# Layer-norm scale-and-shift moved from the vector engine to the scalar engine, with four-deep statistics buffers and a re-spread first half of pass 2

A Trainium2 kernel in raw Bass, reviewed for correctness before it was run.

## The reference

~~~python
import numpy as np
import jax
import jax.numpy as jnp
def _softmax(x, axis=-1):
    return jax.nn.softmax(x, axis=axis)
def _gelu(x):
    return jax.nn.gelu(x, approximate=True)
def _silu(x):
    return jax.nn.silu(x)
def _sigmoid(x):
    return jax.nn.sigmoid(x)
def _layernorm(x, axis=-1, eps=1e-05):
    m = jnp.mean(x, axis=axis, keepdims=True)
    v = jnp.var(x, axis=axis, keepdims=True)
    return (x - m) / jnp.sqrt(v + eps)
def _scatter_add(tgt, idx, src, axis=0):
    return tgt.at[idx].add(src)
def _segment_sum(src, seg, n):
    return jax.ops.segment_sum(src, seg, n)
kernel_name = 'mk_adj_resnorm_d2_adj_r2_0d8848'
def setup_inputs(seed: int=0):
    np.random.seed(seed)
    _w = jnp.asarray
    def _rec_inputs():
        import jax
        import jax.numpy as jnp
        _gk = jax.random.key(seed)
        x = -0.0005207 + 1.001 * jax.random.normal(jax.random.fold_in(_gk, 1), (4096, 128), jnp.float32)
        _a = jax.random.bernoulli(jax.random.fold_in(_gk, 2), 0.00195312, (4096, 4096))
        _a = jnp.logical_or(_a, jnp.swapaxes(_a, -1, -2))
        _a = jnp.logical_or(_a, jnp.eye(4096, dtype=bool))
        _af = _a.astype(jnp.float32)
        _af = _af * jax.random.uniform(jax.random.fold_in(_gk, 3), (4096, 4096), jnp.float32, 0.05, 5.41998)
        adj = _af
        return (x, adj)
    x, adj = _rec_inputs()
    def _L0_gnn_setup():
        import jax, jax.numpy as jnp
        import numpy as np
        N = 4096
        C = 128
        key = jax.random.key(seed)
        k1, k2, k3 = jax.random.split(key, 3)
        x = jax.random.normal(k1, (N, C), dtype=jnp.float32)
        evals = jax.random.uniform(k2, (N,), dtype=jnp.float32)
        evecs = jax.random.normal(k3, (N, N), dtype=jnp.float32)
        t = jnp.ones((1,), dtype=jnp.float32)
        return {'x': x, 'evals': evals, 'evecs': evecs, 't': t}
    _L0_gnn_all = _L0_gnn_setup()
    _L0_gnn_in = {k: v for k, v in _L0_gnn_all.items() if k in ('evals', 't')}
    del _L0_gnn_all
    def _L1_gnn_setup():
        import jax, jax.numpy as jnp
        import numpy as np
        N = 4096
        F_IN = 128
        F_OUT = 128
        key = jax.random.key(seed)
        k1, k2, k3, k4 = jax.random.split(key, 4)
        x = jax.random.normal(k1, (N, F_IN), dtype=jnp.float32)
        adj = jax.random.uniform(k2, (N, N), dtype=jnp.float32)
        bound = 1.0 / np.sqrt(F_IN)
        W = jax.random.uniform(k3, (F_OUT, F_IN), minval=-bound, maxval=bound, dtype=jnp.float32)
        b = jax.random.uniform(k4, (F_OUT,), minval=-bound, maxval=bound, dtype=jnp.float32)
        return {'x': x, 'adj': adj, 'W': W, 'b': b}
    _L1_gnn_all = _L1_gnn_setup()
    _L1_gnn_in = {k: v for k, v in _L1_gnn_all.items() if k in ('W', 'b')}
    del _L1_gnn_all
    return {'x': x, 'adj': adj, 'L0_gnn_evals': _L0_gnn_in['evals'], 'L0_gnn_t': _L0_gnn_in['t'], 'L1_gnn_W': _L1_gnn_in['W'], 'L1_gnn_b': _L1_gnn_in['b']}
def reference(x, adj, L0_gnn_evals, L0_gnn_t, L1_gnn_W, L1_gnn_b):
    import jax
    import jax.numpy as jnp
    def _L0_gnn_ref(x, evals, evecs, t):
        import jax, jax.numpy as jnp
        import numpy as np
        N = 4096
        C = 128
        t_eff = jnp.clip(t[0], 1e-08, None)
        x_spec = jnp.einsum('nk,nc->kc', evecs, x)
        coefs = jnp.exp(-evals * t_eff)[:, None]
        out = jnp.einsum('nk,kc->nc', evecs, coefs * x_spec)
        return out
    def _L1_gnn_ref(x, adj, W, b):
        import jax, jax.numpy as jnp
        import numpy as np
        N = 4096
        F_IN = 128
        F_OUT = 128
        rowsum = adj.sum(axis=1)
        d_inv_sqrt = jnp.power(rowsum, -0.5)
        d_inv_sqrt = jnp.where(jnp.isinf(d_inv_sqrt), 0.0, d_inv_sqrt)
        adj_norm = d_inv_sqrt[:, None] * adj * d_inv_sqrt[None, :]
        h = adj_norm @ x
        return h @ W.T + b
    x = _layernorm(x + _L0_gnn_ref(x, L0_gnn_evals, adj, L0_gnn_t), axis=-1)
    x = _layernorm(x + _L1_gnn_ref(x, adj, L1_gnn_W, L1_gnn_b), axis=-1)
    return x
_drawn_inputs = setup_inputs
def setup_inputs(seed=0):
    import zlib
    import numpy as np
    out = dict(_drawn_inputs(seed))
    spreads = {}
    factors = {}
    for name, (base, spread) in spreads.items():
        noise = np.random.default_rng([zlib.crc32(name.encode()), seed]).standard_normal(out[name].shape)
        drawn = base * np.exp(spread * noise) if base else spread * noise
        out[name] = jnp.asarray(drawn.astype(out[name].dtype))
    for name, factor in factors.items():
        out[name] = (out[name] * factor).astype(out[name].dtype)
    return out
~~~

## The kernel before

This version passed the check below.

~~~python
import concourse.bass as bass
from concourse import mybir
from contextlib import ExitStack
def spectral_gcn_kernel(
    nc: bass.Bass,
    x: bass.AP,
    adj: bass.AP,
    adj_t: bass.AP,
    evals: bass.AP,
    t: bass.AP,
    w_t: bass.AP,
    b: bass.AP,
    out: bass.AP,
):
    fp32 = mybir.dt.float32
    fp32r = mybir.dt.float32r
    ALU = mybir.AluOpType
    ACT = mybir.ActivationFunctionType
    P = nc.NUM_PARTITIONS
    N, C = x.shape
    TILES = N // P
    BANKS = 8
    BANK = N // BANKS
    GROUP = BANK // P
    GROUPS = TILES // GROUP
    RAW = 8
    ROUNDS = TILES // RAW
    HALVES = 2
    HALF = N // HALVES
    HALF_BANKS = BANKS // HALVES
    UNITS = TILES * HALVES
    HIGHS = 4
    LOWS = 2
    STAT = GROUP
    EVAC = 2
    TURN_LAG = 2
    SPLITS_AT = (3, 7)
    EPS = 1e-5
    x_v = x.rearrange("(t p) c -> p t c", p=P)
    out_v = out.rearrange("(t p) c -> p t c", p=P)
    ctx = ExitStack()
    with ctx:
        def sb(name, shape, dt=fp32):
            return ctx.enter_context(nc.sbuf_tensor(name, shape, dt))
        def sem(name):
            return ctx.enter_context(nc.semaphore(name))
        raw = [sb(f"raw{s}", [P, N]) for s in range(RAW)]
        high = [sb(f"high{s}", [P, HALF], fp32r) for s in range(HIGHS)]
        low = [sb(f"low{s}", [P, HALF], fp32r) for s in range(LOWS)]
        stat_row = [sb(f"stat_row{s}", [P, C]) for s in range(2)]
        stat_high = [sb(f"stat_high{s}", [P, C], fp32r) for s in range(STAT)]
        stat_low = [sb(f"stat_low{s}", [P, C], fp32r) for s in range(STAT)]
        nodes = sb("nodes", [P, TILES, C])
        evac = [sb(f"evac{s}", [P, BANK]) for s in range(EVAC)]
        identity = sb("identity", [P, P])
        w_t_sb = sb("w_t_sb", [C, C])
        bias_row = sb("bias_row", [P, C])
        evals_sb = sb("evals_sb", [P, TILES])
        t_sb = sb("t_sb", [P, 1])
        t_eff = sb("t_eff", [P, 1])
        decay = sb("decay", [P, TILES])
        coefs = sb("coefs", [P, TILES])
        row_parts = sb("row_parts", [P, TILES, HALVES])
        row_sum = sb("row_sum", [P, TILES])
        row_zero = sb("row_zero", [P, TILES])
        row_safe = sb("row_safe", [P, TILES])
        row_keep = sb("row_keep", [P, TILES])
        row_pow = sb("row_pow", [P, TILES])
        d_inv = sb("d_inv", [P, TILES])
        minus_half = sb("minus_half", [P, TILES])
        stats = sb("stats", [P, 2, GROUP, 6])
        moments = sb("moments", [P, 2, GROUP, 2])
        var_eps = sb("var_eps", [P, 2, GROUP])
        rstd = sb("rstd", [P, 2, GROUP])
        psum = [ctx.enter_context(nc.psum_tensor(f"bank{k}", [P, BANK], fp32)) for k in range(BANKS)]
        x_loaded = sem("x_loaded")
        x_rest_loaded = sem("x_rest_loaded")
        x_back = [sem(f"x_back{s}") for s in range(2)]
        small_loaded = sem("small_loaded")
        weights_loaded = sem("weights_loaded")
        half_loaded = sem("half_loaded")
        raw_loaded = [sem(f"raw_loaded{s}") for s in range(RAW)]
        high_ready = sem("high_ready")
        low_ready = sem("low_ready")
        stat_ready = sem("stat_ready")
        products_done = sem("products_done")
        constants_ready = sem("constants_ready")
        decay_step = sem("decay_step")
        coefs_ready = sem("coefs_ready")
        bank_done = sem("bank_done")
        evacuated = sem("evacuated")
        turned = sem("turned")
        bank_read = sem("bank_read")
        row_step = sem("row_step")
        row_pow_ready = sem("row_pow_ready")
        d_inv_ready = sem("d_inv_ready")
        norm_step = sem("norm_step")
        var_ready = sem("var_ready")
        rstd_ready = sem("rstd_ready")
        normed = sem("normed")
        bias_added = sem("bias_added")
        result_ready = sem("result_ready")
        stored = sem("stored")
        block = ctx.enter_context(nc.Block())
        def first_tile(pas):
            return RAW if pas == 1 else 0
        def turn_order(pas):
            first = first_tile(pas + 1) // GROUP
            return [first] + [k for k in range(BANKS) if k != first]
        def tiles_of(k):
            return slice(k * GROUP, (k + 1) * GROUP)
        def loop(engine, start, end, tiles, body):
            with engine.Fori(start, end) as i:
                for m in range(tiles):
                    body(i, m, i * tiles + m)
        def peeled(start, end, tiles, body):
            for j in range(start, end):
                body(j // tiles, j % tiles, j)
        @block.sync
        def _(sp):
            def load(source, pas, m, j, row):
                sp.wait_ge(low_ready, (j + (pas * TILES - RAW + 1)) * HALVES)
                sp.dma_start(raw[m][:, :], source[bass.ds(row, P), :]).then_inc(raw_loaded[m], 16)
            sp.dma_start(nodes[:, tiles_of(0), :], x_v[:, tiles_of(0), :]).then_inc(x_loaded, 16)
            sp.dma_start(raw[0][:, 0:HALF], adj[0:P, 0:HALF]).then_inc(half_loaded, 16)
            sp.dma_start(raw[0][:, HALF:N], adj[0:P, HALF:N]).then_inc(raw_loaded[0], 16)
            for m in range(1, RAW):
                if m == 3:
                    sp.dma_start(nodes[:, GROUP:TILES, :], x_v[:, GROUP:TILES, :]).then_inc(x_rest_loaded, 16)
                sp.dma_start(raw[m][:, :], adj[m * P:(m + 1) * P, :]).then_inc(raw_loaded[m], 16)
            loop(sp, 1, ROUNDS, RAW, lambda i, m, j: load(adj, 0, m, j, j * P))
            loop(sp, 0, ROUNDS - 1, RAW, lambda i, m, j: load(adj_t, 1, m, j, (j + RAW) * P))
            for m in range(RAW):
                load(adj_t, 1, m, TILES - RAW + m, m * P)
            sp.wait_ge(stat_ready, 2 * TILES)
            retained = slice(0, RAW)
            sp.dma_start(nodes[:, retained, :], x_v[:, retained, :]).then_inc(x_back[0], 16)
            sp.dma_start(nodes[:, RAW:TILES, :], x_v[:, RAW:TILES, :]).then_inc(x_back[1], 16)
            loop(sp, 1, ROUNDS, RAW, lambda i, m, j: load(adj_t, 2, m, j, j * P))
            for k in range(BANKS):
                sp.wait_ge(result_ready, k + 1)
                sp.dma_start(out_v[:, tiles_of(k), :], nodes[:, tiles_of(k), :]).then_inc(stored, 16)
            sp.wait_ge(stored, 16 * BANKS)
        @block.scalar
        def _(act):
            act.dma_start(evals_sb[:, :], evals).then_inc(small_loaded, 16)
            act.dma_start(t_sb[:, :], t.partition_broadcast(P)).then_inc(small_loaded, 16)
            act.dma_start(w_t_sb[:, :], w_t).then_inc(weights_loaded, 16)
            act.dma_start(bias_row[:, :], b.partition_broadcast(P)).then_inc(weights_loaded, 16)
            act.wait_ge(decay_step, 2)
            act.activation(coefs[:, :], decay[:, :], ACT.Exp).then_inc(coefs_ready, 1)
            def split_high(pas, i, m, j):
                very_first = pas == 0 and isinstance(j, int)
                filled = (1, 1 + ROUNDS, 2 * ROUNDS)[pas] + i
                for h in range(HALVES):
                    if very_first and j == 0 and h == 0:
                        act.wait_ge(half_loaded, 16)
                    else:
                        act.wait_ge(raw_loaded[m], 16 * filled)
                    slot = (m * HALVES + h) % HIGHS
                    u = (j + pas * TILES) * HALVES + h
                    if not (very_first and u < HIGHS):
                        act.wait_ge(products_done, u - (HIGHS - 1))
                    piece = raw[m][:, h * HALF:(h + 1) * HALF]
                    if pas == 0:
                        act.activation(high[slot][:, :], piece, ACT.Copy,
                                       accum_out=row_parts[:, bass.ds(j, 1), h]).then_inc(high_ready, 1)
                    else:
                        act.activation(high[slot][:, :], piece, ACT.Copy).then_inc(high_ready, 1)
            def evacuate(pas):
                for n, k in enumerate(turn_order(pas)):
                    c = pas * BANKS + n
                    h, behind = divmod(n, HALF_BANKS)
                    if behind == HALF_BANKS - 1:
                        act.wait_ge(products_done, (pas + 1) * UNITS - HALVES + h + 1)
                    else:
                        act.wait_ge(bank_done, (pas * HALVES + h) * (HALF_BANKS - 1) + behind + 1)
                    if c >= EVAC:
                        act.wait_ge(turned, c - EVAC + 1)
                    act.activation(evac[c % EVAC][:, :], psum[k][:, :], ACT.Copy).then_inc(evacuated, 1)
            peeled(0, RAW, RAW, lambda i, m, j: split_high(0, i, m, j))
            loop(act, 1, ROUNDS, RAW, lambda i, m, j: split_high(0, i, m, j))
            for pas in (1, 2):
                split_high(pas, 0, 0, 0)
                evacuate(pas - 1)
                peeled(1, RAW, RAW, lambda i, m, j: split_high(pas, i, m, j))
                loop(act, 1, ROUNDS, RAW, lambda i, m, j: split_high(pas, i, m, j))
            evacuate(2)
        @block.tensor
        def _(pe):
            def product(k, stationary, part, start=False, stop=False):
                cols = slice((k % HALF_BANKS) * BANK, (k % HALF_BANKS + 1) * BANK)
                return pe.matmul(psum[k][:, :], stationary[:, :], part[:, cols], start=start, stop=stop)
            def products(pas, m, j, first=False):
                pe.wait_ge(stat_ready, j + (pas * TILES + 1))
                for h in range(HALVES):
                    u = (j + pas * TILES) * HALVES + h
                    high_slot, low_slot = (m * HALVES + h) % HIGHS, (m * HALVES + h) % LOWS
                    banks = range(h * HALF_BANKS, (h + 1) * HALF_BANKS)
                    if first and pas:
                        pe.wait_ge(bank_read, (pas - 1) * BANKS + (h + 1) * HALF_BANKS)
                    pe.wait_ge(high_ready, u + 1)
                    for k in banks:
                        product(k, stat_low[m], high[high_slot], start=first)
                    for k in banks:
                        product(k, stat_high[m], high[high_slot])
                    pe.wait_ge(low_ready, u + 1)
                    for k in banks:
                        mm = product(k, stat_high[m], low[low_slot])
                    mm.then_inc(products_done, 1)
            def turn(pas, n):
                k, c = turn_order(pas)[n], pas * BANKS + n
                pe.wait_ge(evacuated, c + 1)
                for m in range(GROUP):
                    cols = slice(m * P, (m + 1) * P)
                    if pas < 2:
                        mm = pe.transpose(psum[k][:, cols], evac[c % EVAC][:, cols], identity[:, :])
                    else:
                        mm = pe.matmul(psum[k][:, cols], evac[c % EVAC][:, cols], w_t_sb[:, :],
                                       start=True, stop=True)
                mm.then_inc(turned, 1)
            def last_products(pas):
                m = GROUP - 1
                pe.wait_ge(stat_ready, (pas + 1) * TILES)
                for n, k in enumerate(turn_order(pas)):
                    h = n // HALF_BANKS
                    high_slot, low_slot = (m * HALVES + h) % HIGHS, (m * HALVES + h) % LOWS
                    u = (pas + 1) * UNITS - HALVES + h
                    if n % HALF_BANKS == 0:
                        pe.wait_ge(high_ready, u + 1)
                    product(k, stat_low[m], high[high_slot])
                    product(k, stat_high[m], high[high_slot])
                    if n % HALF_BANKS == 0:
                        pe.wait_ge(low_ready, u + 1)
                    mm = product(k, stat_high[m], low[low_slot], stop=True)
                    mm.then_inc(products_done if n % HALF_BANKS == HALF_BANKS - 1 else bank_done, 1)
                    if n >= TURN_LAG:
                        turn(pas, n - TURN_LAG)
                for n in range(BANKS - TURN_LAG, BANKS):
                    turn(pas, n)
            pe.wait_ge(constants_ready, 3)
            for pas in range(3):
                if pas == 2:
                    pe.wait_ge(weights_loaded, 32)
                peeled(0, GROUP, GROUP, lambda i, m, j: products(pas, m, j, first=(j == 0)))
                loop(pe, 1, GROUPS - 1, GROUP, lambda i, m, j: products(pas, m, j))
                peeled(TILES - GROUP, TILES - 1, GROUP, lambda i, m, j: products(pas, m, j))
                last_products(pas)
        @block.gpsimd
        def _(pool):
            pool.memset(minus_half[:, :], -0.5).then_inc(constants_ready, 1)
            pool.memset(identity[:, :], 0.0).then_inc(constants_ready, 1)
            pool.wait_ge(constants_ready, 2)
            pool.affine_select(out=identity[:, :], in_=identity[:, :], compare_op=ALU.not_equal, fill=1.0,
                               base=0, pattern=[[-1, P]], channel_multiplier=1)\
                .then_inc(constants_ready, 1)
            def split_stationary(pas, m, j):
                q = j + pas * TILES
                tile = j + first_tile(pas)
                if isinstance(tile, int):
                    tile %= TILES
                rows = nodes[:, bass.ds(tile, 1), :]
                flat = rows.rearrange("p a c -> p (a c)")
                pool.wait_ge(x_loaded, 16)
                if not (isinstance(j, int) and q < STAT):
                    pool.wait_ge(products_done, (q - (STAT - 1)) * HALVES)
                if pas == 2:
                    pool.tensor_tensor(stat_row[m % 2][:, :].unsqueeze(1), rows,
                                       d_inv[:, bass.ds(tile, 1)].unsqueeze(2).broadcast_to([P, 1, C]), ALU.mult)
                    pool.drain()
                    flat = stat_row[m % 2][:, :]
                pool.tensor_copy(stat_high[m][:, :], flat)
                pool.drain()
                pool.tensor_tensor(stat_low[m][:, :], flat, stat_high[m][:, :].bitcast(fp32), ALU.subtract)\
                    .then_inc(stat_ready, 1)
            def rstds(c):
                pool.wait_ge(var_ready, c + 1)
                pool.tensor_scalar(var_eps[:, c % 2, :], moments[:, c % 2, :, 1], EPS, None, ALU.add)
                pool.drain()
                pool.tensor_tensor(rstd[:, c % 2, :], var_eps[:, c % 2, :], minus_half[:, 0:GROUP], ALU.pow)\
                    .then_inc(rstd_ready, 1)
            def add_bias(group):
                pool.drain()
                rows = nodes[:, bass.ds(group * GROUP, GROUP), :]
                pool.tensor_tensor(rows, rows, bias_row[:, :].unsqueeze(1).broadcast_to([P, GROUP, C]), ALU.add)\
                    .then_inc(bias_added, 1)
            pool.wait_ge(x_loaded, 16)
            peeled(0, GROUP, GROUP, lambda i, m, j: split_stationary(0, m, j))
            pool.wait_ge(x_rest_loaded, 16)
            loop(pool, 1, GROUPS, GROUP, lambda i, m, j: split_stationary(0, m, j))
            pool.wait_ge(bank_read, 1)
            peeled(0, GROUP, GROUP, lambda i, m, j: split_stationary(1, m, j))
            pool.wait_ge(bank_read, BANKS)
            loop(pool, 1, GROUPS - RAW // GROUP, GROUP, lambda i, m, j: split_stationary(1, m, j))
            pool.wait_ge(row_step, 4)
            pool.tensor_tensor(row_pow[:, :], row_safe[:, :], minus_half[:, :], ALU.pow).then_inc(row_pow_ready, 1)
            peeled(TILES - RAW, TILES, GROUP, lambda i, m, j: split_stationary(1, m, j))
            pool.wait_ge(d_inv_ready, 1)
            rstds(0)
            pool.wait_ge(normed, 1)
            peeled(0, GROUP, GROUP, lambda i, m, j: split_stationary(2, m, j))
            pool.wait_ge(weights_loaded, 32)
            add_bias(0)
            for k in range(1, BANKS):
                rstds(k)
                pool.wait_ge(normed, k + 1)
                tile = k + GROUP - 1
                split_stationary(2, tile % GROUP, tile)
                if tile % GROUP == GROUP - 1:
                    add_bias(tile // GROUP)
            start = (BANKS + GROUP - 1) // GROUP
            peeled(BANKS + GROUP - 1, (start + 1) * GROUP, GROUP, lambda i, m, j: split_stationary(2, m, j))
            add_bias(start)
            with pool.Fori(start + 1, GROUPS) as i:
                for m in range(GROUP):
                    split_stationary(2, m, i * GROUP + m)
                add_bias(i)
            for k in range(BANKS):
                rstds(BANKS + k)
        @block.vector
        def _(dve):
            dve.wait_ge(small_loaded, 32)
            dve.tensor_scalar(t_eff[:, :], t_sb[:, :], 1e-8, -1.0, ALU.max, ALU.mult).then_inc(decay_step, 1)
            dve.wait_ge(decay_step, 1)
            dve.tensor_scalar(decay[:, :], evals_sb[:, :], t_eff[:, 0:1], None, ALU.mult).then_inc(decay_step, 1)
            def split_low(pas, m, j, h):
                u = (j + pas * TILES) * HALVES + h
                high_slot, low_slot = (m * HALVES + h) % HIGHS, (m * HALVES + h) % LOWS
                dve.wait_ge(high_ready, u + 1)
                if not (isinstance(j, int) and u < LOWS):
                    dve.wait_ge(products_done, u - (LOWS - 1))
                dve.tensor_tensor(low[low_slot][:, :], raw[m][:, h * HALF:(h + 1) * HALF],
                                  high[high_slot][:, :].bitcast(fp32), ALU.subtract).then_inc(low_ready, 1)
            def split_tile(pas, m, j):
                for h in range(HALVES):
                    split_low(pas, m, j, h)
            steps = [0]
            def step_done(instruction):
                instruction.then_inc(norm_step, 1)
                steps[0] += 1
                dve.wait_ge(norm_step, steps[0])
            def row_stats(c, rows):
                s = c % 2
                for m in range(GROUP):
                    last = dve.bn_stats(stats[:, s, m, :], rows[:, m, :])
                step_done(last)
                for m in range(GROUP):
                    last = dve.bn_aggr(moments[:, s, m, :], stats[:, s, m, :])
                last.then_inc(var_ready, 1)
            def normalise(c, rows):
                s = c % 2
                dve.wait_ge(rstd_ready, c + 1)
                for m in range(GROUP):
                    last = dve.tensor_scalar(rows[:, m, :], rows[:, m, :], moments[:, s, m, 0:1],
                                             rstd[:, s, m:m + 1], ALU.subtract, ALU.mult)
                return last
            def bank(k):
                return psum[k][:, :].rearrange("p (m c) -> p m c", m=GROUP)
            def node_rows(k):
                return nodes[:, tiles_of(k), :]
            peeled(0, RAW, RAW, lambda i, m, j: split_tile(0, m, j))
            loop(dve, 1, ROUNDS, RAW, lambda i, m, j: split_tile(0, m, j))
            dve.wait_ge(coefs_ready, 1)
            dve.wait_ge(stat_ready, TILES)
            for n, k in enumerate(turn_order(0)):
                dve.wait_ge(turned, n + 1)
                dve.tensor_tensor(node_rows(k), bank(k),
                                  coefs[:, tiles_of(k)].unsqueeze(2).broadcast_to([P, GROUP, C]), ALU.mult)\
                    .then_inc(bank_read, 1)
                if n in SPLITS_AT:
                    split_low(1, 0, 0, SPLITS_AT.index(n))
            peeled(1, RAW, RAW, lambda i, m, j: split_tile(1, m, j))
            dve.tensor_tensor(row_sum[:, :], row_parts[:, :, 0], row_parts[:, :, 1], ALU.add).then_inc(row_step, 1)
            dve.wait_ge(row_step, 1)
            dve.tensor_scalar(row_zero[:, :], row_sum[:, :], 0.0, None, ALU.is_equal).then_inc(row_step, 1)
            dve.tensor_scalar(row_keep[:, :], row_sum[:, :], 0.0, None, ALU.not_equal).then_inc(row_step, 1)
            dve.wait_ge(row_step, 3)
            dve.tensor_tensor(row_safe[:, :], row_sum[:, :], row_zero[:, :], ALU.add).then_inc(row_step, 1)
            loop(dve, 1, ROUNDS, RAW, lambda i, m, j: split_tile(1, m, j))
            dve.wait_ge(row_pow_ready, 1)
            dve.tensor_tensor(d_inv[:, :], row_pow[:, :], row_keep[:, :], ALU.mult).then_inc(d_inv_ready, 1)
            dve.wait_ge(x_back[0], 16)
            for n, k in enumerate(turn_order(1)):
                if n == RAW // GROUP:
                    dve.wait_ge(x_back[1], 16)
                dve.wait_ge(turned, BANKS + n + 1)
                dve.tensor_tensor(node_rows(k), bank(k), node_rows(k), ALU.add).then_inc(bank_read, 1)
                if n == 0:
                    dve.wait_ge(bank_read, BANKS + 1)
                    row_stats(0, node_rows(0))
                if n == 2:
                    normalise(0, node_rows(0)).then_inc(normed, 1)
                if n in SPLITS_AT:
                    split_low(2, 0, 0, SPLITS_AT.index(n))
            dve.wait_ge(bank_read, 2 * BANKS)
            for j in range(1, BANKS):
                split_low(2, j, j, 0)
                row_stats(j, node_rows(j))
                split_low(2, j, j, 1)
                normalise(j, node_rows(j)).then_inc(normed, 1)
            loop(dve, 1, ROUNDS, RAW, lambda i, m, j: split_tile(2, m, j))
            dve.wait_ge(bias_added, BANKS)
            for k in range(BANKS + 1):
                if k < BANKS:
                    dve.wait_ge(turned, 2 * BANKS + k + 1)
                    for m in range(GROUP):
                        tile = k * GROUP + m
                        last = dve.scalar_tensor_tensor(out=nodes[:, tile, :], in0=bank(k)[:, m, :],
                                                        scalar=d_inv[:, tile:tile + 1], in1=nodes[:, tile, :],
                                                        op0=ALU.mult, op1=ALU.add)
                    step_done(last)
                    row_stats(BANKS + k, node_rows(k))
                if k:
                    normalise(BANKS + k - 1, node_rows(k - 1)).then_inc(result_ready, 1)
def kernel(**inputs):
    import numpy as _np
    import concourse.bacc as _bacc
    from concourse import mybir as _mybir
    from concourse.bass_utils import run_bass_kernel_spmd as _run
    x, adj = _np.asarray(inputs["x"]), _np.asarray(inputs["adj"])
    n, c = x.shape
    partitions = 128
    laid_out = {
        "x": x,
        "adj": adj,
        "adj_t": adj.T,
        "evals": _np.asarray(inputs["L0_gnn_evals"]).reshape(n // partitions, partitions).T,
        "t": _np.asarray(inputs["L0_gnn_t"]),
        "w_t": _np.asarray(inputs["L1_gnn_W"]).T,
        "b": _np.asarray(inputs["L1_gnn_b"]),
    }
    nc = _bacc.Bacc("TRN2", target_bir_lowering=False, num_devices=1)
    arrays, args = {}, []
    for name, a in laid_out.items():
        a = _np.ascontiguousarray(a)
        arrays[f"in_{name}_dram"] = a
        args.append(nc.dram_tensor(f"in_{name}_dram", a.shape, _mybir.dt.from_np(a.dtype), kind="ExternalInput").ap())
    args.append(nc.dram_tensor("out_0_dram", (n, c), _mybir.dt.float32, kind="ExternalOutput").ap())
    spectral_gcn_kernel(nc, *args)
    r = _run(nc, [arrays], core_ids=[0])
    return r.results[0]["out_0_dram"]
~~~

## The change

The vector engine carries the low-part splits as well as both layer norms, so the normalising step moves to the scalar engine as one Identity activation per tile, with `rstd` as scale and `-mean * rstd` as bias. GpSimd now also computes that shift. The statistics buffers grow from two to `NORMS = 4` slots so that the three engines can run further apart. The eight group norms are spread over the first `EARLY = 16` tiles of pass 2, one group for every two tiles, and group 0 stays on the vector engine because pass 2 cannot start without it.

~~~diff
--- before.py
+++ after.py
@@ -32,8 +32,10 @@
     HIGHS = 4
     LOWS = 2
     STAT = GROUP
     EVAC = 2
+    NORMS = 4
+    EARLY = 2 * RAW
     TURN_LAG = 2
     SPLITS_AT = (3, 7)
     EPS = 1e-5
     x_v = x.rearrange("(t p) c -> p t c", p=P)
@@ -67,12 +69,14 @@
         row_keep = sb("row_keep", [P, TILES])
         row_pow = sb("row_pow", [P, TILES])
         d_inv = sb("d_inv", [P, TILES])
         minus_half = sb("minus_half", [P, TILES])
-        stats = sb("stats", [P, 2, GROUP, 6])
-        moments = sb("moments", [P, 2, GROUP, 2])
-        var_eps = sb("var_eps", [P, 2, GROUP])
-        rstd = sb("rstd", [P, 2, GROUP])
+        stats = sb("stats", [P, NORMS, GROUP, 6])
+        moments = sb("moments", [P, NORMS, GROUP, 2])
+        minus_mean = sb("minus_mean", [P, NORMS, GROUP])
+        var_eps = sb("var_eps", [P, NORMS, GROUP])
+        rstd = sb("rstd", [P, NORMS, GROUP])
+        shift = sb("shift", [P, NORMS, GROUP])
         psum = [ctx.enter_context(nc.psum_tensor(f"bank{k}", [P, BANK], fp32)) for k in range(BANKS)]
         x_loaded = sem("x_loaded")
         x_rest_loaded = sem("x_rest_loaded")
         x_back = [sem(f"x_back{s}") for s in range(2)]
@@ -177,16 +181,32 @@
                         act.wait_ge(bank_done, (pas * HALVES + h) * (HALF_BANKS - 1) + behind + 1)
                     if c >= EVAC:
                         act.wait_ge(turned, c - EVAC + 1)
                     act.activation(evac[c % EVAC][:, :], psum[k][:, :], ACT.Copy).then_inc(evacuated, 1)
+            def normalise(c, k):
+                act.wait_ge(rstd_ready, c + 1)
+                for m in range(GROUP):
+                    rows = nodes[:, k * GROUP + m, :]
+                    last = act.activation(rows, rows, ACT.Identity, bias=shift[:, c % NORMS, m:m + 1],
+                                          scale=rstd[:, c % NORMS, m:m + 1])
+                return last
             peeled(0, RAW, RAW, lambda i, m, j: split_high(0, i, m, j))
             loop(act, 1, ROUNDS, RAW, lambda i, m, j: split_high(0, i, m, j))
-            for pas in (1, 2):
-                split_high(pas, 0, 0, 0)
-                evacuate(pas - 1)
-                peeled(1, RAW, RAW, lambda i, m, j: split_high(pas, i, m, j))
-                loop(act, 1, ROUNDS, RAW, lambda i, m, j: split_high(pas, i, m, j))
+            split_high(1, 0, 0, 0)
+            evacuate(0)
+            peeled(1, RAW, RAW, lambda i, m, j: split_high(1, i, m, j))
+            loop(act, 1, ROUNDS, RAW, lambda i, m, j: split_high(1, i, m, j))
+            split_high(2, 0, 0, 0)
+            evacuate(1)
+            for j in range(1, EARLY):
+                split_high(2, j // RAW, j % RAW, j)
+                k, rest = divmod(j, 2)
+                if rest == 0 and k < BANKS:
+                    normalise(k, k).then_inc(normed, 1)
+            loop(act, EARLY // RAW, ROUNDS, RAW, lambda i, m, j: split_high(2, i, m, j))
             evacuate(2)
+            for k in range(BANKS):
+                normalise(BANKS + k, k).then_inc(result_ready, 1)
         @block.tensor
         def _(pe):
             def product(k, stationary, part, start=False, stop=False):
                 cols = slice((k % HALF_BANKS) * BANK, (k % HALF_BANKS + 1) * BANK)
@@ -273,12 +293,20 @@
                 pool.drain()
                 pool.tensor_tensor(stat_low[m][:, :], flat, stat_high[m][:, :].bitcast(fp32), ALU.subtract)\
                     .then_inc(stat_ready, 1)
             def rstds(c):
+                n = c % NORMS
                 pool.wait_ge(var_ready, c + 1)
-                pool.tensor_scalar(var_eps[:, c % 2, :], moments[:, c % 2, :, 1], EPS, None, ALU.add)
+                if c - NORMS >= BANKS:
+                    pool.wait_ge(result_ready, c - NORMS - BANKS + 1)
+                elif c >= NORMS:
+                    pool.wait_ge(normed, c - NORMS + 1)
+                pool.tensor_scalar(minus_mean[:, n, :], moments[:, n, :, 0], -1.0, None, ALU.mult)
+                pool.tensor_scalar(var_eps[:, n, :], moments[:, n, :, 1], EPS, None, ALU.add)
                 pool.drain()
-                pool.tensor_tensor(rstd[:, c % 2, :], var_eps[:, c % 2, :], minus_half[:, 0:GROUP], ALU.pow)\
+                pool.tensor_tensor(rstd[:, n, :], var_eps[:, n, :], minus_half[:, 0:GROUP], ALU.pow)
+                pool.drain()
+                pool.tensor_tensor(shift[:, n, :], minus_mean[:, n, :], rstd[:, n, :], ALU.mult)\
                     .then_inc(rstd_ready, 1)
             def add_bias(group):
                 pool.drain()
                 rows = nodes[:, bass.ds(group * GROUP, GROUP), :]
@@ -296,23 +324,21 @@
             pool.tensor_tensor(row_pow[:, :], row_safe[:, :], minus_half[:, :], ALU.pow).then_inc(row_pow_ready, 1)
             peeled(TILES - RAW, TILES, GROUP, lambda i, m, j: split_stationary(1, m, j))
             pool.wait_ge(d_inv_ready, 1)
             rstds(0)
-            pool.wait_ge(normed, 1)
-            peeled(0, GROUP, GROUP, lambda i, m, j: split_stationary(2, m, j))
-            pool.wait_ge(weights_loaded, 32)
-            add_bias(0)
-            for k in range(1, BANKS):
-                rstds(k)
-                pool.wait_ge(normed, k + 1)
-                tile = k + GROUP - 1
-                split_stationary(2, tile % GROUP, tile)
-                if tile % GROUP == GROUP - 1:
-                    add_bias(tile // GROUP)
-            start = (BANKS + GROUP - 1) // GROUP
-            peeled(BANKS + GROUP - 1, (start + 1) * GROUP, GROUP, lambda i, m, j: split_stationary(2, m, j))
-            add_bias(start)
-            with pool.Fori(start + 1, GROUPS) as i:
+            for j in range(EARLY):
+                if j % GROUP == 0:
+                    pool.wait_ge(normed, j // GROUP + 1)
+                split_stationary(2, j % GROUP, j)
+                k, rest = divmod(j, 2)
+                if rest and k < BANKS and k:
+                    rstds(k)
+                if j % GROUP == GROUP - 1:
+                    if j < GROUP:
+                        pool.wait_ge(weights_loaded, 32)
+                    add_bias(j // GROUP)
+            pool.wait_ge(normed, BANKS)
+            with pool.Fori(EARLY // GROUP, GROUPS) as i:
                 for m in range(GROUP):
                     split_stationary(2, m, i * GROUP + m)
                 add_bias(i)
             for k in range(BANKS):
@@ -339,22 +365,17 @@
                 instruction.then_inc(norm_step, 1)
                 steps[0] += 1
                 dve.wait_ge(norm_step, steps[0])
             def row_stats(c, rows):
-                s = c % 2
+                s = c % NORMS
+                if c >= NORMS:
+                    dve.wait_ge(rstd_ready, c - NORMS + 1)
                 for m in range(GROUP):
                     last = dve.bn_stats(stats[:, s, m, :], rows[:, m, :])
                 step_done(last)
                 for m in range(GROUP):
                     last = dve.bn_aggr(moments[:, s, m, :], stats[:, s, m, :])
                 last.then_inc(var_ready, 1)
-            def normalise(c, rows):
-                s = c % 2
-                dve.wait_ge(rstd_ready, c + 1)
-                for m in range(GROUP):
-                    last = dve.tensor_scalar(rows[:, m, :], rows[:, m, :], moments[:, s, m, 0:1],
-                                             rstd[:, s, m:m + 1], ALU.subtract, ALU.mult)
-                return last
             def bank(k):
                 return psum[k][:, :].rearrange("p (m c) -> p m c", m=GROUP)
             def node_rows(k):
                 return nodes[:, tiles_of(k), :]
@@ -388,31 +409,33 @@
                 if n == 0:
                     dve.wait_ge(bank_read, BANKS + 1)
                     row_stats(0, node_rows(0))
                 if n == 2:
-                    normalise(0, node_rows(0)).then_inc(normed, 1)
+                    dve.wait_ge(rstd_ready, 1)
+                    for m in range(GROUP):
+                        last = dve.tensor_scalar(nodes[:, m, :], nodes[:, m, :], rstd[:, 0, m:m + 1],
+                                                 shift[:, 0, m:m + 1], ALU.mult, ALU.add)
+                    last.then_inc(normed, 1)
                 if n in SPLITS_AT:
                     split_low(2, 0, 0, SPLITS_AT.index(n))
             dve.wait_ge(bank_read, 2 * BANKS)
-            for j in range(1, BANKS):
-                split_low(2, j, j, 0)
-                row_stats(j, node_rows(j))
-                split_low(2, j, j, 1)
-                normalise(j, node_rows(j)).then_inc(normed, 1)
-            loop(dve, 1, ROUNDS, RAW, lambda i, m, j: split_tile(2, m, j))
+            for j in range(1, EARLY):
+                split_low(2, j % RAW, j, 0)
+                k, rest = divmod(j + 1, 2)
+                if rest == 0 and k < BANKS:
+                    row_stats(k, node_rows(k))
+                split_low(2, j % RAW, j, 1)
+            loop(dve, EARLY // RAW, ROUNDS, RAW, lambda i, m, j: split_tile(2, m, j))
             dve.wait_ge(bias_added, BANKS)
-            for k in range(BANKS + 1):
-                if k < BANKS:
-                    dve.wait_ge(turned, 2 * BANKS + k + 1)
-                    for m in range(GROUP):
-                        tile = k * GROUP + m
-                        last = dve.scalar_tensor_tensor(out=nodes[:, tile, :], in0=bank(k)[:, m, :],
-                                                        scalar=d_inv[:, tile:tile + 1], in1=nodes[:, tile, :],
-                                                        op0=ALU.mult, op1=ALU.add)
-                    step_done(last)
-                    row_stats(BANKS + k, node_rows(k))
-                if k:
-                    normalise(BANKS + k - 1, node_rows(k - 1)).then_inc(result_ready, 1)
+            for k in range(BANKS):
+                dve.wait_ge(turned, 2 * BANKS + k + 1)
+                for m in range(GROUP):
+                    tile = k * GROUP + m
+                    last = dve.scalar_tensor_tensor(out=nodes[:, tile, :], in0=bank(k)[:, m, :],
+                                                    scalar=d_inv[:, tile:tile + 1], in1=nodes[:, tile, :],
+                                                    op0=ALU.mult, op1=ALU.add)
+                step_done(last)
+                row_stats(BANKS + k, node_rows(k))
 def kernel(**inputs):
     import numpy as _np
     import concourse.bacc as _bacc
     from concourse import mybir as _mybir
~~~

## The check

The check is the build for the chip, then a run in the instruction-level simulator with its race detector on. The run must end, and the outputs must be finite and agree with the reference within bounds. The ways it can end:

A. it passes
B. a data race: two accesses to the same memory (SBUF, PSUM or DRAM) that nothing orders, a PSUM bank conflict among them
C. a semaphore race: a wait that different increments can meet, or an increment or clear that is not ordered with a wait and can change what the wait sees
D. deadlock or hang: instructions wait on each other for ever, whether the build finds the cycle, the simulator stops, or the run times out
E. NaN or inf turns up in an output or on the way
F. wrong values: finite, but they differ from the reference by more than the check allows
G. a read of memory that was never written or still holds another tile's data, or an access out of bounds
H. the build refuses the kernel: no space, an operand or instruction that the hardware rules do not allow, or a check of the builder such as low-precision accumulation
I. the chip stops the program with an error

## The review, before the run

**Circular waits in pass 2 (the riskiest area).** Three in-order engines now wait on each other.
- Vector runs `row_stats(k)` at j = 2k-1, between the two low splits.
- GpSimd runs `rstds(k)` at j = 2k+1.
- Scalar runs `normalise(k, k)` after `split_high` at j = 2k.

Before `rstds(k)`, GpSimd needs `normed >= k//2 + 1`, which for k ≥ 1 is an earlier norm. It also needs products through tile 2k-3.

`row_stats(k)` follows `split_low` of tile 2k-1, half 0. That needs the first half-product of tile 2k-2 and the high part of tile 2k-1. Scalar issues that high part after `normalise(k-1)` and before `normalise(k)`. The stationary of tile 2k-2 precedes `rstds(k)` on GpSimd. Every dependency points to a smaller k.

- k = 1: GpSimd tiles 0–3 need only `normed >= 1`, which vector supplies at n == 2.
- k = 7: `rstds(7)` at j = 15 waits for `products_done >= 152`, which is tile 11. Scalar issues the high parts through tile 14 before `normalise(7)`, so those of tile 11 do not wait for `rstds(7)`.
- `pool.wait_ge(normed, BANKS)` is met by one vector increment and seven scalar ones (j = 2, 4, …, 14).

**Tail.** `evacuate(2)` depends only on PE, so scalar reaches `normalise(8)`. `rstds(12)` waits for `result_ready >= 1`, and `row_stats(12)` waits for `rstd_ready >= 9`. Neither closes a cycle.

**`normed` has two incrementing engines.** This place deserves the least trust. Vector's increment reaches GpSimd's `wait_ge(normed, 1)`, which precedes `rstds(1)`. That raises `rstd_ready` to 2, and only then can scalar make its first increment. The increments are therefore totally ordered, and no wait can be met by the wrong one.

**Slot reuse with four slots.**
- `moments` and `stats`: `row_stats(c)` waits for `rstd_ready >= c-3`. That means `rstds(c-4)` has finished reading, and so `bn_aggr(c-4)` has finished too.
- `rstd` and `shift`: `rstds(c)` waits for `normed >= c-3` when c is 4–11, and for `result_ready >= c-11` when c is 12–15. Each is the completion of the reader of slot c-4. For c = 4 that reader is vector's `tensor_scalar`, which carries the first `normed` increment.
- `minus_mean` and `var_eps` stay on GpSimd, with drains between producer and consumer.

**`nodes`.** `normalise(k)` writes a group after vector's add and `bn_stats`, ordered through `var_ready` and `rstd_ready`. GpSimd reads a group only after `normed >= j // GROUP + 1`. `add_bias` drains and then follows that group's last stationary. Vector's final reads wait for `bias_added >= 8`. The output DMA waits for `result_ready`, which scalar now raises. Only the last of four activations increments, which suffices because the Trainium skill's PSUM page calls the scalar and vector queues strict FIFO.

**Loop coverage.** Vector and scalar cover tiles 0–15 unrolled, then `loop(…, EARLY // RAW, ROUNDS, …)` covers 16–31. GpSimd covers 0–15, then groups 4–7. `filled = 8 + i` with `i = j // RAW` gives 9 for tiles 8–15, matching the first pass-2 reload. `bias_added` is raised 4 + 4 = 8 times. `norm_step` is counted in Python, outside any hardware loop.

**Operands.** `Identity` takes `[P, 1]` fp32 scale and bias, which the skill's ScalarE page allows, and it lists identity as filler in every table set. The two vector pointer scalars share a dtype, and everything starts at partition 0.

**Space.** The statistics buffers grow from about 320 to 768 bytes per partition. The total is near 209.7 KB, under the roughly 213 KB usable.

**Numerics.** `x*rstd - mean*rstd` replaces `(x-mean)*rstd`. Row means should not dwarf their spread here, so the fp32 rounding cost is small. The variance and `EPS` path is unchanged. All four `moments` entries of a slot are written before they are read.

**PSUM.** Bank traffic keeps its waits on `turned`, `evacuated` and `bank_read`. The new scalar work touches only SBUF.

Chances: A 88%, B 3%, C 3%, D 2%, E 0.5%, F 1%, G 0.5%, H 1.5%, I 0.5%.

Forecast: A

## The result

The version passed the check.

## Which parts matter

Each of these was run through the same check:

- the change without its part at lines 300 to 343 (from `pool.wait_ge(normed, 1)`) of the kernel before: read memory that it had not written, or went out of bounds ("RuntimeError: Attempt to read data for sbuf tensor moments (id: 50) accessed memory that's uninitialized")

## Why

**Slot index of the statistics.** The part of the change at lines 300 to 343 covers the new GpSimd loop and, at its end, the index in `row_stats`, which goes from `s = c % 2` to `s = c % NORMS` with its new wait. `rstds` lies outside that part and already uses `n = c % NORMS`.

Without the part, `row_stats(2)` writes slot 0 while `rstds(2)` reads slot 2, which nothing has written. The run stopped on exactly that tensor: "Attempt to read data for sbuf tensor moments (id: 50) accessed memory that's uninitialized". `var_ready` could not help, because it counts groups and knows nothing of slots. In the full change both sides use `NORMS`, so the count and the slot agree.

That run took out the loop and the index together. The tensor named fits the index by reading. The new loop under the old index, and the reverse, were not run.

**Reuse of the four slots.** In the tail two new waits carry the order.
- `row_stats(12)` overwrites the `moments` slot that `rstds(8)` reads. Only `dve.wait_ge(rstd_ready, c - NORMS + 1)`, which is `rstd_ready >= 9`, orders them.
- `rstds(12)` overwrites the `rstd` and `shift` slot that scalar's `normalise(8, 0)` reads. Only `pool.wait_ge(result_ready, c - NORMS - BANKS + 1)`, which is `result_ready >= 1`, orders those.

Dropping either would leave two engines unordered on one slot (not run).

For c = 4 to 11 the `normed` wait inside `rstds` repeats what the loop already gives. `rstds(5)` needs `normed >= 2`, and GpSimd waited for 3 at j = 8. `rstds(7)` needs 4, and GpSimd waited for 4 at j = 12. `rstds(8)` to `rstds(11)` follow `pool.wait_ge(normed, BANKS)`.

**Circular waits.** GpSimd issues `rstds(k)` at j = 2k+1 and waits for `normed >= j // GROUP + 1` at j = 0, 4, 8 and 12.
- At j = 4 it needs 2, so scalar's `normalise(1, 1)` must have finished. Its `rstds(1)` was issued at j = 3.
- At j = 8 it needs 3, and `rstds(2)` was issued at j = 5.
- At j = 12 it needs 4, and `rstds(3)` was issued at j = 7.

The wait for 8 after the loop follows `rstds(7)` at j = 15. With one norm per four tiles, `rstds(1)` would fall behind the wait at j = 4 and GpSimd would hold up its own input (not run).

Vector issues `row_stats(k)` at j = 2k-1. The low split in front of it needs the high part of that tile, which scalar issues after `normalise(k-1, k-1)` (for k = 1, after `evacuate(1)`) and before `normalise(k, k)`. Apart from the chain `row_stats(k)`, `rstds(k)`, `normalise(k, k)` inside one norm, the waits counted here point to earlier norms.

**Two engines raising `normed`.** Vector makes increment 1. GpSimd waits for it at j = 0, before its first stationary of pass 2, and issues `rstds(1)` only later. Scalar's first `normalise` needs `rstd_ready >= 2`, so its increments come after vector's.

**The data.** `shift` is `minus_mean` times `rstd`, and the drains keep that chain in order. Scalar and vector both apply `rows * rstd + shift`, which equals the old expression apart from rounding. `moments` is now read by GpSimd alone, so `rstd_ready` is enough to free it.

The evidence does not show which of the other waits the run needs, nor the size of the rounding difference.

## On a chip

`normalise` raises its semaphore only on the last of four activations, and the output DMA reads all four tiles after it. The Trainium skill's PSUM page calls the ScalarE queue strict FIFO, which supports this, but nothing shown measures the completion of four such activations on a chip.

## The review in hindsight

The forecast was right. The step that decided it was the ordering of the three engines, "Every dependency points to a smaller k", together with "Slot reuse with four slots", where each reuse was tied to the finish of the reader four groups earlier. Both hold when counted out, if the first is read as leaving aside the chain `row_stats(k)`, `rstds(k)`, `normalise(k, k)` inside one norm.

There is one real gap. The only run with a part left out failed, by reading, on the agreement of slot indices between `row_stats` and `rstds`. The review covers this by "All four `moments` entries of a slot are written before they are read" and takes the common modulus for granted in its slot-reuse section, without setting `s = c % NORMS` beside `n = c % NORMS`. That comparison takes two lines of code and shows that group 2 lands in the slot that GpSimd reads.

The slot-reuse section also lists all the waits as equals. For c = 4 to 11 the `normed` wait in `rstds` is already implied by the group waits and `pool.wait_ge(normed, BANKS)`, while the `result_ready` wait for c = 12 to 15 stands alone. No run decides whether `normed` really deserved the least trust.

## What to carry to other kernels

When a ring of buffers grows, compare the slot expression in every writer and reader before counting semaphores. A counting semaphore says that a group is done, not where it was put, and a reader with the new modulus can meet a slot that the old writer never fills. Then find, for each reuse, the wait, the drain or the chain of them that orders every earlier reader before the next writer, in the tail as well as in the steady loop.
